# A change to a kernel

A Trainium2 kernel in raw Bass. Each change is traced through the code before it is run; then its result is given, and at the end why.

## The inputs

From the reference program:

~~~python
kernel_name = 'mk_gnn_preln_d4_gnn_r32_34ef06'
~~~

The reference program's inputs, by name, type and shape:

~~~text
x: float32 [3125, 256]
src: int32 [53125]
dst: int32 [53125]
edge_attr_4: float32 [53125, 4]
edge_attr_64: float32 [53125, 64]
L0_gnn_gamma: float32 [256]
L0_gnn_beta: float32 [256]
L0_gnn_W1: float32 [256, 256]
L0_gnn_a_src1: float32 [4, 64]
L0_gnn_a_dst1: float32 [4, 64]
L0_gnn_b1: float32 [256]
L0_gnn_W2: float32 [256, 256]
L0_gnn_a_src2: float32 [8, 32]
L0_gnn_a_dst2: float32 [8, 32]
L0_gnn_b2: float32 [256]
L0_gnn_Wu: float32 [512, 256]
L0_gnn_bu: float32 [256]
L1_gnn_mlp_w: float32 [5, 512, 256]
L1_gnn_mlp_b: float32 [5, 256]
L1_gnn_ew1: float32 [5, 1, 128]
L1_gnn_ew2: float32 [5, 3, 128]
L1_gnn_bn_g: float32 [5, 256]
L1_gnn_bn_b: float32 [5, 256]
L2_gnn_W: float32 [256, 256]
L2_gnn_b: float32 [256]
L3_gnn_W1: float32 [256, 576]
L3_gnn_b1: float32 [256]
L3_gnn_W2: float32 [256, 256]
L3_gnn_b2: float32 [256]
L3_gnn_W_ih: float32 [768, 256]
L3_gnn_b_ih: float32 [768]
L3_gnn_W_hh: float32 [768, 256]
L3_gnn_b_hh: float32 [768]
~~~

## The kernel

This version passes the check below. Parts that the changes do not touch are left out, as marked.

~~~python
from contextlib import ExitStack
import numpy as np
import concourse.bass as bass
from concourse import mybir
F32 = mybir.dt.float32
F16 = mybir.dt.float16
BF16 = mybir.dt.bfloat16
I32 = mybir.dt.int32
U32 = mybir.dt.uint32
ALU = mybir.AluOpType
ACT = mybir.ActivationFunctionType
AX = mybir.AxisListType
ET = mybir.EngineType
P = 128
N = 3125
NT = -(-N // P)
NP = NT * P
D = 256
E = 53125
CH = -(-E // P)
EP = CH * P
U = 4
GR = 128
NB = 4
S = GR * NB
GROUPS = S // U
CHX = CH + U
SL = 440
assert SL >= CH + NT - 1 and S >= CH + NT - 1 + NT * (U - 1) - (U - 1) and GROUPS % 4 == 0
# ... lines 30 to 36 stand in the diff
CT = GROUPS * CS
ROUNDS = GROUPS // 4
AT = 256
HALVES = 512
CARRY, AT_BITS = 512, 3
WIDE = 4 * CS * WD
# ... lines 43 to 49 stand in the diff
HW = 16
HD = 512
HEAD = HD // HW + 1
SUMS = HW * HEAD
ROW = SUMS + 4
HALF = ROW // 2
PLAN_CHUNKS = 34
ED = 64
PADSRC, PADDST = NP - 1, 4095
# ... lines 59 to 70 left out
PIECES = (0, 1) + tuple(range(PT, NT + 1, PT))
LAG = 3
LO = 2048.0
FEAT, FEAT_LO = NP - 64, NP - 32
# ... lines 75 to 79 left out
class Order:
    def __init__(self, engine, semaphore):
        self.engine, self.semaphore, self.base, self.n = engine, semaphore, 0, 0
    def did(self, instruction):
        instruction.then_inc(self.semaphore, 1)
        self.n += 1
        return self.n
    def need(self, n):
        self.engine.wait_ge(self.semaphore, self.base + n)
    def link(self, instruction):
        self.need(self.did(instruction))
    def skip(self, n):
        self.engine.nop().then_inc(self.semaphore, n)
        self.n += n
        return self.n
    def begin(self, per, first=0):
        self.start, self.per = self.base + self.n - first * per, per
    def enter(self, i):
        self.base, self.n = self.start + i * self.per, 0
    def leave(self, rounds):
        assert self.n == self.per, (self.n, self.per)
        self.base, self.n = self.start + rounds * self.per, 0
# ... lines 102 to 107 left out
def read_registers(nc, table, at, count, engine, top):
    _, values = nc.values_load_multi_w_load_instructions(
        table[0:1, bass.ds(at, count)], engines=[engine], min_val=0, max_val=top,
        skip_runtime_bounds_check_because="the table is clamped to this range when it is made")
    return values
def program(nc, a, out):
    top = ExitStack()
    with top:
# ... lines 116 to 127 left out
        def is_first(j):
            return isinstance(j, int) and j == 0
# ... lines 130 to 143 left out
        group_table = sb("group_table", [1, GROUPS], I32)
# ... lines 145 to 151 left out
        dinv_dram, dinv_out = dram("dinv_dram", [NP], F32), sem("dinv_out", True)
# ... lines 153 to 159 left out
        waits_passed = sem("waits_passed", True)
# ... lines 161 to 183 left out
        attr4_step = sb("attr4_step", [P, S, 4], F32, early)
# ... lines 185 to 190 left out
        count_dram = dram("count_dram", [NP, PITCH], F16)
# ... lines 192 to 196 left out
        with ExitStack() as ctx:
# ... lines 198 to 200 left out
            with nc.Block() as block:
                @block.sync
                def _(sp):
                    for rows, name, there in ((dst_raw, "dst", dst_in), (src_raw, "src", raw_in)):
                        sp.dma_start(rows[:], a[name][0:EP].rearrange("(b p e) -> p b e", b=KB, p=KP)).then_inc(there, 16)
                    sp.dma_start(next_raw[:].unsqueeze(2), a["dst"][P:P + EP].rearrange("(b p e) -> p b e", b=KB, p=KP)[:, :, 0:1]).then_inc(heads_in, 16)
# ... lines 207 to 226 left out
        def norm_vector(dve, name, source):
            order, var_ready, root_ready, scales_ready = (sem(name + x) for x in ("_order", "_var_ready", "_root_ready", "_scales_ready"))
# ... lines 229 to 269 left out
        def apply_tiles(source, target, ready):
            for t in range(NT):
                nc.scalar.activation(target[:, t, :], source[:, t, :], ACT.Relu, bias=shift[:, t:t + 1], scale=rstd[:, t:t + 1]).then_inc(ready, 1)
        with_acc = top.enter_context(ExitStack())
        acc = sb("acc", [P, NT, ROW], F32, with_acc)
# ... lines 275 to 281 left out
        with ExitStack() as ctx:
# ... lines 283 to 321 left out
            heads = acc[:, 16, 0:CH]
# ... lines 323 to 364 left out
            with nc.Block() as block:
                @block.gpsimd
                def _(pool):
# ... lines 368 to 370 left out
                    nc.gpsimd.iota(step_no_i, pattern=[[1, CT]], base=0, channel_multiplier=0).then_inc(iotas_made, 1)
                    nc.gpsimd.iota(iota_key_i[:], pattern=[[1, NT], [NT, WD]], base=0, channel_multiplier=0).then_inc(iotas_made, 1)
# ... lines 373 to 377 left out
                    for b in range(NB):
                        for rows, name in ((srcrow[:, b, :], "src"), (dstrow[:, b, :], "dst"),
                                           (attrrow[:, b].rearrange("p e c -> p (e c)"), "attr4")):
                            table = a[name].rearrange("(c e) -> c e", c=CHX) if name != "attr4" else \
# ... lines 382 to 470 left out
                def _(dve):
# ... lines 472 to 569 left out
                    flat = [KP, KB, P]
# ... lines 571 to 621 left out
                    flat = [GR, NB, P]
# ... lines 623 to 643 left out
                def _(act):
# ... lines 645 to 656 left out
                    for n in range(6):
                        at = slice(n % 2 * (CT // 2), (n % 2 + 1) * (CT // 2))
                        act.wait_ge(turned_ready, n + 1)
                        nc.scalar.copy((key_step, lo_step, window)[n // 2][:, at], turned[n % 4][0:(P, P, 1)[n // 2], 0:CT // 2]).then_inc(key_taken, 1)
        with ExitStack() as ctx:
# ... lines 662 to 768 left out
            with nc.Block() as block:
                @block.scalar
                def _(act):
                    for t in range(NT):
                        if t >= 2:
                            act.wait_ge(zT_ps, t - 1)
                        nc.scalar.activation(zs[:, t % 2, :], h0[:, t, :], ACT.Identity, bias=shift[:, t:t + 1],
                                             scale=rstd[:, t:t + 1]).then_inc(z_ready, 1)
# ... lines 777 to 797 left out
                def _(dve):
# ... lines 799 to 802 left out
                    for t in range(NT):
# ... lines 804 to 806 left out
                        own = acc[:, t, 0:SUMS].rearrange("p (h c) -> p h c", h=HW)
# ... lines 808 to 814 left out
                def _(sp):
                    sp.dma_start(dinv_dram.rearrange("(t p) -> p t", p=P), dinv[:]).then_inc(dinv_out, 16)
                    for t in range(NT):
                        sp.wait_ge(score_out, t + 1)
                        sp.dma_start(att_dram[t * P:(t + 1) * P, :], acc[:, t, :]).then_inc(rows_out, 16)
# ... lines 820 to 822 left out
        def rounds(engine, work):
            for k in range(4):
                work(k, k, 0)
            with engine.Fori(1, GROUPS // 4 - 1) as i:
                for k in range(4):
                    work(i * 4 + k, k, i)
            for k in range(4):
                work(GROUPS - 4 + k, k, GROUPS // 4 - 1)
        def within(j, ahead):
            return not isinstance(j, int) or j + ahead < GROUPS
        with ExitStack() as ctx:
# ... lines 834 to 836 left out
            with ExitStack() as inner:
                idx = [sb(f"idx{r}", [P, U], I32, inner) for r in range(4)]
                rows = [sb(f"rows{r}", [P, U, ROW], F32, inner) for r in range(4)]
# ... lines 840 to 851 left out
                taken = x_sb[:].bitcast(F16)
# ... lines 853 to 855 left out
                best = sb("best", [P, HW], F32, inner)
                fall = [sb(f"fall{q}", [P, HW], F32, inner) for q in range(2)]
                scale = [sb(f"scale{q}", [P, HW], F32, inner) for q in range(2)]
                p_out = ps("p_out", [P, 2, 512], F32, inner)
                counts = ps("counts", [P, CS * AT], F32, inner)
# ... lines 861 to 864 left out
                p_node = ps("p_node", [P, 512], F32, inner)
                p_top = p_node[:, 0:U * (HW + 1)].rearrange("p (u h) -> p u h", u=U)
                p_tab = p_node[:, P:P + 2 * U * HW].rearrange("p (u h) -> p u h", u=U)
# ... lines 868 to 878 stand in the diff
                    return rows[r][:, :, 0:SUMS].rearrange("p u (h c) -> p u h c", h=HW)[:, :, :, HEAD - 1]
                with nc.Block() as block:
                    @block.sync
                    def _(sp):
                        def work(g, k, i):
                            q = k % 2
                            if not (isinstance(g, int) and g < 2):
                                sp.wait_ge(run_ready, g - 1)
                                sp.wait_ge(hotT_ready, g - 1)
                                sp.nop().then_inc(waits_passed, 1)
                            for u in range(U):
                                sp.dma_start(pen[q][u * HW:(u + 1) * HW, :],
                                             pen_dram[bass.ds(g * (U * P) + u * P, P)].partition_broadcast(HW)).then_inc(rep_in[q], 16)
# ... lines 892 to 916 stand in the diff
                        def indices(g, r):
                            nc.scalar.copy(idx[r][:], src_step[:, bass.ds(g * U, U)]).then_inc(idx_ready, 1)
                        def take_scores(g, r, i):
                            act.wait_ge(rows_in[r], i * 64 + 64)
                            if not (isinstance(g, int) and g == 0):
                                act.wait_ge(turned_in, g)
# ... lines 923 to 929 stand in the diff
                                m = nc.scalar.activation(away[:, u, :], iota_row[:], ACT.Abs, bias=column(dl_step, g * U + u), scale=-1.0)
                            m.then_inc(away_ready, 1)
                            act.wait_ge(away_ready, g + 1)
                            nc.scalar.activation(hot[r][:], away[:], ACT.Relu, bias=1.0, scale=-1.0).then_inc(hot_ready, 1)
                        def node_hot(g, q, n):
                            act.wait_ge(rep_in[q], n * 80 + 80)
                            if not is_first(g):
                                act.wait_ge(tab_ready, g)
                            nc.scalar.activation(apart[:], dl_rep[q][:], ACT.Abs, bias=pidx[:, 0:1], scale=-1.0).then_inc(apart_ready, 1)
                            act.wait_ge(apart_ready, g + 1)
# ... lines 940 to 945 stand in the diff
                        def evacuate(b, n, r):
                            act.wait_ge(counted, n)
# ... lines 948 to 954 stand in the diff
                                           ).then_inc(evacuated, 1)
                        def work(j, k, i):
                            act.wait_ge(arg_ready, j + 1)
                            nc.scalar.activation(slots(k), zz[:], ACT.Exp).then_inc(weight_ready, 1)
                            if within(j, 2):
                                take_scores(j + 2, *after(k, i, 2))
                            if within(j, 1):
                                r, n = after(k, i, 1)
                                node_hot(j + 1, r % 2, n * 2 + r // 2)
                            if within(j, 2):
                                edge_hot(j + 2, (k + 2) % 4)
                            if within(j, 4):
                                indices(j + 4, k)
                            if within(j, 1):
                                rescale(j + 1, (k + 1) % 2)
                            evacuate(j, j + 1, i if k == 0 else None)
                            if isinstance(j, int) and j == 3:
                                act.wait_ge(blank_ready, 2)
                                act.dma_start(rec_dram[0:SL * P, :].rearrange("(p n r) c -> p n (r c)", p=P, r=BLANK),
                                              blank[:].rearrange("p r c -> p (r c)").unsqueeze(1).broadcast_to([P, SL // BLANK, BLANK * REC])
                                              ).then_inc(blank_out, 16)
# ... lines 976 to 983 left out
                        rounds(act, work)
                    @block.gpsimd
                    def _(pool):
                        def gather(r, u):
# ... lines 988 to 1001 stand in the diff
                            for u in range(U):
# ... lines 1003 to 1009 stand in the diff
                        def turn(g):
                            pe.wait_ge(scores_ready, g + 1)
                            if not is_first(g):
                                pe.wait_ge(rhs_ready, g)
                            pe.nop().then_inc(waits_passed, 1)
                            nc.tensor.transpose(p_in, scores[:], ident[:]).then_inc(turned_in, 1)
                        def turn_back(g):
                            pe.wait_ge(run_ready, g + 1)
                            if not is_first(g):
# ... lines 1019 to 1021 left out
                        def node_tops(g, r):
                            pe.wait_ge(rhs_ready, g + 1)
                            pe.wait_ge(hot_ready, g + 1)
                            if not is_first(g):
                                pe.wait_ge(arg_ready, g)
# ... lines 1027 to 1029 left out
                        def look_up(g, tile):
                            pe.wait_ge(hotT_ready, g + 1)
                            pe.wait_ge(hi_ready, g + 1)
                            if not is_first(g):
                                pe.wait_ge(arg_ready, g)
# ... lines 1035 to 1037 left out
                            m.then_inc(tab_ready, 1)
                        def add_up(j, k, u):
                            pe.wait_ge(msg_ready, j * U + u + 1)
                            if u == 0 and not is_first(j):
                                pe.wait_ge(added, j)
# ... lines 1043 to 1050 stand in the diff
                            if not is_first(j):
                                pe.wait_ge(evacuated, j)
                            for v in range(CS * AT // HALVES):
                                nc.tensor.matmul(counts[:, v * HALVES:(v + 1) * HALVES], ident16[:], nothing[:], start=True, stop=False,
                                                 skip_group_check=True)
                        def carry(at):
                            nc.tensor.matmul(counts[:, 0:WC].rearrange("p (k d) -> p k d", d=WD), ident16[:], taken[:, :, bass.ds(at, WD)],
# ... lines 1058 to 1061 left out
                        def work(j, k, tiles):
# ... lines 1063 to 1066 left out
                            (word,) = read_registers(nc, step_word, j, 1, ET.PE, 2 ** 24 - 1)
# ... lines 1068 to 1073 left out
                            pe.wait_ge(hots_ready, j + 1)
                            for v in range(CS):
                                m = count(q, v, at_word(word, v))
                            m.then_inc(counted, 1)
# ... lines 1078 to 1096 left out
                        def body(i, last):
                            tiles = read_registers(nc, group_table, i * 4 + 1, 3 if last else 4, ET.PE, NT - 1)
                            for k in range(4):
                                work(i * 4 + k, k, tiles)
                        pe.wait_ge(empty_ready, 1)
# ... lines 1102 to 1104 left out
                        look_up(0, read_registers(nc, group_table, 0, 1, ET.PE, NT - 1)[0])
                        turn(1)
                        body(0, False)
                        with pe.Fori(1, GROUPS // 4 - 1) as i:
                            body(i, False)
                        body(GROUPS // 4 - 1, True)
                    @block.vector
                    def _(dve):
# ... lines 1113 to 1115 left out
                        own_slots = acc[:, :, 0:SUMS].rearrange("p t (h c) -> p t h c", h=HW)[:, :, :, HEAD - 1]
                        o.link(TT(hi, own_slots, lo, ALU.add))
                        o.did(nc.vector.memset(own_slots, 1.0))
                        o.did(nc.vector.memset(acc[:, :, SUMS:], 0.0))
# ... lines 1120 to 1127 stand in the diff
                            nc.vector.tensor_tensor_scan(run[:], pen[q][:], p_in, -BIG, ALU.add, ALU.max).then_inc(run_ready, 1)
                        def run_ends(g):
                            grp = bass.ds(g * U, U)
                            dve.wait_ge(run_turned, g + 1)
                            TS(rhs[:, :, HW], last_step[:, grp], PRESENT, None, ALU.mult)
                            TT(rhs[:, :, 0:HW], p_run, last_step[:, grp].unsqueeze(2).broadcast_to([P, U, HW]), ALU.mult).then_inc(rhs_ready, 1)
# ... lines 1134 to 1136 left out
                        def node_max():
                            return TT(found[:], p_top[:, :, 0:HW], absent[:].unsqueeze(2).broadcast_to([P, U, HW]), ALU.add)
                        def group_max():
                            return nc.vector.tensor_reduce(best[:], found[:].rearrange("p u h -> p h u"), AX.X, ALU.max)
                        def with_own(tile):
                            return TT(best[:], best[:], flat(tab[:, bass.ds(tile, 1), 0:HW]), ALU.add)
# ... lines 1143 to 1146 left out
                        def falls(g, q, tile):
                            TT(fall[q][:], flat(tab[:, bass.ds(tile, 1), HW:]), best[:], ALU.subtract).then_inc(fall_ready, 1)
                        def new_top(g, tile):
                            dve.wait_ge(fall_ready, g + 1)
                            TT(flat(tab[:, bass.ds(tile, 1), HW:]), best[:], best[:], ALU.max).then_inc(hi_ready, 1)
                        def count_hots(g, q, first, last):
                            for v in range(first, last):
                                TS(lo_hot[q][:, v, :], iota_bf[:], column(lo_step, g * CS + v), None, ALU.is_equal)
                                one = TS(key_hot[q][:, v, :], iota_key[:], column(key_step, g * CS + v), None, ALU.is_equal)
                            if last == CS:
                                one.then_inc(hots_ready, 1)
                        def edge_places(k, i):
                            if k == 0:
                                return TS(own_tile[:], src_tile[:], column(iota_row, i), None, ALU.is_equal)
                            if k == 1:
                                return nc.vector.tensor_tensor_scan(run_place[:], own_tile[:], own_tile[:], column(offset, i), ALU.add, ALU.max)
                            if k == 2:
                                return TT(run_place[:], run_place[:], own_tile[:], ALU.mult)
                            return TT(place_sum[:], place_sum[:], run_place[:], ALU.add)
                        def weigh(j, k, u):
# ... lines 1167 to 1200 stand in the diff
                            weigh(j, k, 0)
                            if not ahead:
                                for u in range(1, U):
# ... lines 1204 to 1215 stand in the diff
                            o.need(n)
                            n = o.did(with_own(tile_after))
# ... lines 1218 to 1236 stand in the diff
                        o.link(no_edge(0))
                        o.link(node_max())
                        o.link(group_max())
# ... lines 1240 to 1243 left out
                        new_top(0, tile)
                        count_hots(0, 0, 0, CS)
                        run_up(1, 1, 0)
# ... lines 1247 to 1264 stand in the diff
            with ExitStack() as inner:
                den = sb("den", [P, NT, HW], F32, inner)
                val = sb("val", [P, 5, HD], F32, inner)
# ... lines 1268 to 1285 left out
                with nc.Block() as block:
# ... lines 1287 to 1362 left out
                    def _(pe):
# ... lines 1364 to 1390 left out
                        for part, n in ((p_val[0], 4), (p_val[1], 2)):
                            first = 0 if n == 4 else 2 * D
# ... lines 1393 to 1399 left out
        with ExitStack() as ctx:
# ... lines 1401 to 1465 left out
            (turned, rest_ready, high_ready, low_ready, sums, low_out, agg_ready, news, new_ready, chunk_used, scales_ready,
             var_ready, root_ready, bn_order, scaled, w_loaded, new_taken, top_loaded) = (sem("l_" + x) for x in (
# ... lines 1468 to 1474 left out
            def load_chunk(sp, l, i, q):
                sp.wait_ge(chunk_used, l * NC + i * 2 + q + 1)
                sp.nop().then_inc(waits_passed, 1)
# ... lines 1478 to 1511 left out
            with nc.Block() as block:
# ... lines 1513 to 1549 left out
                def _(pe):
                    pe.nop().then_inc(chunk_used, 2)
                    with pe.Fori(0, LAYERS) as l:
                        pe.wait_ge(w_loaded, l * 16)
                        for t in range(NT + LAG):
                            if t < NT:
                                if t in PIECES:
                                    pe.wait_ge(scaled, l * (len(PIECES) - 1) + PIECES.index(t) + 1)
# ... lines 1558 to 1580 left out
                def _(act):
                    act.nop().then_inc(new_ready, 2)
                    def take_new(l, c):
                        act.wait_ge(news, l * (2 * NC) + c * 2 + 2)
                        for m in range(2):
                            act.wait_ge(new_taken, l * (2 * NC) + c * 2 + m + 3)
                            act.nop().then_inc(waits_passed, 1)
                            nc.scalar.activation(hT[:, m, bass.ds(c * W, W)], node_sum[m][:], ACT.Relu,
                                                 bias=bn_tab[:, bass.ds(l, 1), 0, m]).then_inc(new_ready, 1)
                    def norm_piece(piece):
                        own = slice(PIECES[piece] * P, min(PIECES[piece + 1] * P, FEAT))
                        for m in range(2):
                            r = nc.scalar.activation(hT[:, m, own], hT[:, m, own], ACT.Relu, bias=bn_rs[:, 2, m:m + 1],
                                                     scale=bn_rs[:, 1, m:m + 1])
# ... lines 1595 to 1683 left out
        with ExitStack() as ctx:
# ... lines 1685 to 1690 left out
            rows = [sb(f"g_rows{q}", [P, NP], F16, ctx) for q in range(2)]
# ... lines 1692 to 1771 left out
            with nc.Block() as block:
# ... lines 1773 to 1793 left out
                def _(pe):
                    def work(t, q, i):
                        pe.wait_ge(rowsT_in[q], i * 16 + 16)
                        pe.wait_ge(x_added, t + 1)
                        for k in range(NT):
                            m = nc.tensor.matmul(p_conv[q % 2][:].rearrange("p n d -> p (n d)"), rowsT[q][:, k, :],
                                                 hw_parts[:, k].rearrange("p n d -> p (n d)"), start=(k == 0), stop=(k == NT - 1))
                        m.then_inc(conv_ready, 1)
# ... lines 1802 to 1804 left out
                def _(act):
# ... lines 1806 to 1814 left out
                    def work(t, q, i):
                        count_row(t + 1, (q + 1) % 2, i * 2 + (q + 1) // 2)
                        low_sums(t, q, i)
# ... lines 1818 to 1821 left out
                def _(dve):
                    dve.nop().then_inc(x_added, 2)
                    o = Order(dve, g_order)
                    def finish(t, q):
# ... lines 1826 to 1832 left out
                        own = x_sb[:, bass.ds(t, 1), :].rearrange("p o d -> p (o d)")
                        nc.vector.scalar_tensor_tensor(own, sum_sb[q][:], inv_deg[q][:, 0:1], own, ALU.mult, ALU.add).then_inc(x_added, 1)
                    def work(t, q, i):
                        o.enter(t)
                        finish(t, q % 2)
# ... lines 1838 to 1842 left out
        with ExitStack() as ctx:
# ... lines 1844 to 1850 left out
            with ExitStack() as inner:
                row_parts = sb("row_parts", [P, NT, 3, D], BF16, inner)
                attr_w = sb("attr_w", [P, D], F32, inner)
                with ExitStack() as inmost:
# ... lines 1855 to 1860 left out
                    applied, turned, taken, products, row_ready, col_ready, col_out, w_zero, high_ready, rest_ready, mid_ready = (
                        sem("m_" + x) for x in ("applied", "turned", "taken", "products", "row_ready", "col_ready", "col_out", "w_zero",
                                                "high_ready", "rest_ready", "mid_ready"))
                    with nc.Block() as block:
# ... lines 1865 to 1915 left out
                        def _(dve):
# ... lines 1917 to 1921 left out
                            for t in range(NT + 2):
# ... lines 1923 to 1927 left out
                                if 1 <= t <= NT:
                                    dve.wait_ge(high_ready, t)
                                    own = row_f[:, (t - 1) % 4, :]
# ... lines 1931 to 1961 left out
                with nc.Block() as block:
# ... lines 1963 to 1981 left out
                    def _(pool):
                        def gather(g, q):
                            pool.wait_ge(idx_ready, g + 3)
                            pool.wait_ge(pre_added, g + 1)
                            pool.nop().then_inc(waits_passed, 1)
                            for u in range(4):
                                nc.gpsimd.indirect_dma_start(
                                    col_rows[q][:, u, :], None, col_dram,
                                    bass.IndirectOffsetOnAxis(ap=idx[q][:, u:u + 1].bitcast(U32), axis=0)).then_inc(rows_in[q], 16)
# ... lines 1991 to 1995 left out
                    def _(pe):
# ... lines 1997 to 2007 left out
                        def products(g, q, i, tiles):
                            pe.wait_ge(turned_sb, g + 1)
                            pe.wait_ge(pre_added, g + 1)
                            for v in range(2):
                                for half in range(2):
                                    own = slice(half * ED, (half + 1) * ED)
# ... lines 2014 to 2124 left out
                        def work(g, q, i, tiles, slot, n):
                            choose(g + 2, q, i + 1, slot, n)
                            sum_parts(g + 1, 1 - q, i + q)
                            add_sums(g, q, tiles)
# ... lines 2129 to 2158 left out
            stored = sem("stored")
# ... lines 2160 to 2177 left out
                    def store(t, q, i):
                        pool.wait_ge(rows_ready, t + 1)
                        pool.nop().then_inc(waits_passed, 1)
                        pool.dma_start(out[bass.ds(t * P, P), :], x_sb[:, bass.ds(t, 1), :].rearrange("p o d -> p (o d)")).then_inc(stored, 16)
# ... lines 2182 to 2195 left out
                    def work(t, q, i):
                        if not (isinstance(t, int) and t == NT - 1):
                            pe.wait_ge(copies, t + 1)
                            turn(t + 1, 1 - q)
                        pe.wait_ge(slot_ready, t + 1)
                        pe.wait_ge(rz_ready, t)
                        pe.wait_ge(tanh_in, t)
                        for k in range(2):
                            nc.tensor.matmul(p_rz[q][:], hslot[q][:, k, :], wh[:, k, 0:2 * D], start=(k == 0), stop=False)
                        for k in range(2):
                            nc.tensor.matmul(p_n[q][:, D:], hslot[q][:, k, :], wh[:, k, 2 * D:], start=(k == 0), stop=(k == 1))
                        pe.wait_ge(copies, t + 2)
                        for k in range(2):
                            nc.tensor.matmul(p_rz[q][:], aggT[q][:, k, :], wi[:, k, 0:2 * D], start=False, stop=(k == 1))
                        for k in range(2):
                            r = nc.tensor.matmul(p_n[q][:, 0:D], aggT[q][:, k, :], wi[:, k, 2 * D:], start=(k == 0), stop=(k == 1))
                        r.then_inc(gates_ps, 1)
# ... lines 2213 to 2222 left out
                    def work(t, q, i):
                        left = NT - t if isinstance(t, int) else NT
                        if left > 1:
                            take_sums(t + 1, 1 - q)
                        act.wait_ge(rz_ready, t + 2)
                        nc.scalar.activation(gates[q][:], gates[q][:], ACT.Sigmoid).then_inc(rz_done, 1)
                        if left > 2:
                            take_state(t + 2, q)
                        act.wait_ge(tanh_in, t + 2)
                        nc.scalar.activation(cand[q][:, 0:D], cand[q][:, 0:D], ACT.Tanh).then_inc(tanh_done, 1)
# ... lines 2233 to 2244 left out
                    def work(t, q, i):
                        o.enter(t)
                        left = NT - t if isinstance(t, int) else NT
                        if left > 2:
                            dve.wait_ge(turns, t + 1)
                            copy_sums(t + 2, q)
                        o.did(STT(gates[q][:], b2[:, 0:2 * D], column(degsrc, t), bh[:, 0:2 * D], ALU.mult, ALU.add))
                        o.did(STT(cand[q][:, 0:D], b2[:, 2 * D:], column(degsrc, t), bi[:, 2 * D:], ALU.mult, ALU.add))
                        dve.wait_ge(gates_ps, t + 2)
                        o.need(o.n)
                        TT(gates[q][:], p_rz[q][:], gates[q][:], ALU.add).then_inc(rz_ready, 1)
                        TT(cand[q][:, 0:D], p_n[q][:, 0:D], cand[q][:, 0:D], ALU.add)
                        o.link(TT(cand[q][:, D:], p_n[q][:, D:], bh[:, 2 * D:], ALU.add))
                        dve.wait_ge(rz_done, t + 1)
                        o.link(TT(cand[q][:, D:], cand[q][:, D:], gates[q][:, 0:D], ALU.mult))
                        TT(cand[q][:, 0:D], cand[q][:, 0:D], cand[q][:, D:], ALU.add).then_inc(tanh_in, 1)
                        dve.wait_ge(tanh_done, t + 1)
                        own = x_sb[:, bass.ds(t, 1), :].rearrange("p o d -> p (o d)")
                        o.did(TT(own, own, cand[q][:, 0:D], ALU.add))
                        o.link(TT(cand[q][:, D:], h3[:, bass.ds(t, 1), :].rearrange("p o d -> p (o d)"), cand[q][:, 0:D], ALU.subtract))
                        o.link(TT(cand[q][:, D:], cand[q][:, D:], gates[q][:, D:], ALU.mult))
                        TT(own, own, cand[q][:, D:], ALU.add).then_inc(rows_ready, 1)
# ... lines 2267 to 2286 left out
    def padded(array, rows, fill=0):
# ... lines 2288 to 2307 left out
~~~

## The check

Each version is built for the chip and then run in the instruction-level simulator with its race detector on. The run must end, and the outputs must be finite and agree with the reference within bounds. A version can fail by a data race, a semaphore race, a deadlock, NaN or inf, wrong values, a read of memory that it has not written, or a refusal by the build. The simulator fills memory that was never written with NaN and refuses most reads of bytes that still belong to an earlier tile.

## Change 1, to the kernel above

~~~diff
--- before.py
+++ after.py
@@ -30,7 +30,8 @@
 KB = 4
 KP = CH // KB
 PRESENT = 2.0 ** 100
-PER = 11
+PER = 10
+PIECE = (0, 7, 13, 19, 25)
 WD = 10
 WC = WD * NT
 CS = 6
@@ -43,7 +44,7 @@
 PITCH = 3584
 TENTH, TENTH_BITS = 3277, 15
 assert KP * KB == CH and WC <= AT and WIDE + WD <= AT and CT % 2 == 0 and CT // 2 <= 512
-assert CT >= CH + -(-NP // WD) and (CT - CH + 1) * WD <= PITCH and 4096 * TENTH < 2 ** 24
+assert CT >= CH + -(-NP // WD) and (CT - CH - 4 * CS + 1) * WD + AT <= PITCH and PIECE[-1] == NT and 4096 * TENTH < 2 ** 24
 HJ = 425
 HP = E // HJ
 HB = 17
@@ -868,11 +869,11 @@
                 rows_in = [sem(f"a_rows_in{r}") for r in range(4)]
                 rep_in = [sem(f"a_rep_in{q}") for q in range(2)]
                 (idx_ready, scores_ready, turned_in, run_ready, run_turned, rhs_ready, hot_ready, away_ready, tops, fall_ready, hi_ready,
-                 scale_ready, hotT_ready, tab_ready, arg_ready, weight_ready, msg_ready, sums_ready, added,
+                 scale_ready, hotT_ready, tab_ready, arg_ready, weight_ready, msg_ready, summed, scaled, added,
                  hots_ready, counted, evacuated, empty_ready, x_out, stored, apart_ready, g_order) = (sem("a_" + x) for x in (
                      "idx_ready", "scores_ready", "turned_in", "run_ready", "run_turned", "rhs_ready", "hot_ready", "away_ready", "tops",
                      "fall_ready", "hi_ready", "scale_ready", "hotT_ready", "tab_ready", "arg_ready", "weight_ready", "msg_ready",
-                     "sums_ready", "added", "hots_ready", "counted", "evacuated", "empty_ready", "x_out", "stored", "apart_ready", "order"))
+                     "summed", "scaled", "added", "hots_ready", "counted", "evacuated", "empty_ready", "x_out", "stored", "apart_ready", "order"))
                 def heads(ap):
                     return ap.rearrange("p (h c) -> p h c", h=HW)
                 def slots(r):
@@ -892,25 +893,33 @@
                             sp.dma_start(dl_rep[q][:], dl_dram[bass.ds(g * U, U), :].partition_broadcast(P)).then_inc(rep_in[q], 16)
                             if isinstance(g, int) and g == 1:
                                 sp.dma_start(x_dram, x_sb[:]).then_inc(x_out, 16)
-                            if k == 3 and not is_first(i):
-                                store(i - 1, i)
-                        def store(r, i):
-                            sp.wait_ge(evacuated, i * 4)
+                            if not (isinstance(i, int) and i < 2):
+                                store(i - 2, PIECE[k], PIECE[k + 1], i * 64 + (k * 16 - 112))
+                        def store(r, first, last, before):
+                            sp.wait_ge(evacuated, r * 4 + 4)
                             sp.nop().then_inc(waits_passed, 1)
-                            sp.wait_ge(stored, i * 16)
+                            sp.wait_ge(stored, before)
                             sp.nop().then_inc(waits_passed, 1)
                             table = store_table[:].rearrange("o r v -> o (r v)")
-                            (to,) = read_registers(nc, table, r * 2, 1, ET.SP, PITCH - WIDE)
+                            (to,) = read_registers(nc, table, r * 2, 1, ET.SP, PITCH - AT)
                             (side,) = read_registers(nc, table, r * 2 + 1, 1, ET.SP, AT)
-                            sp.dma_start(count_dram.rearrange("(k p) n -> p k n", p=P)[:, :, bass.ds(to, WIDE)],
-                                         taken[:, :, bass.ds(side, WIDE)]).then_inc(stored, 16)
+                            sp.dma_start(count_dram.rearrange("(k p) n -> p k n", p=P)[:, first:last, bass.ds(to, AT)],
+                                         taken[:, first:last, bass.ds(side, AT)]).then_inc(stored, 16)
                         sp.nop().then_inc(stored, 16)
-                        rounds(sp, work)
+                        for i in range(2):
+                            for k in range(4):
+                                work(i * 4 + k, k, i)
+                        with sp.Fori(2, ROUNDS - 1) as i:
+                            for k in range(4):
+                                work(i * 4 + k, k, i)
+                        for k in range(4):
+                            work(GROUPS - 4 + k, k, ROUNDS - 1)
                         sp.dma_start(wu[:], a["Wu"].rearrange("(k p) d -> p k d", k=4)).then_inc(c_in, 16)
                         for name, w in (("b1", slice(0, 256)), ("b2", slice(256, HD)), ("bu", slice(HD, HD + D))):
                             sp.dma_start(brow[:, w], a[name].partition_broadcast(P)).then_inc(c_in, 16)
-                        store(ROUNDS - 1, ROUNDS)
-                        sp.wait_ge(stored, ROUNDS * 16 + 16)
+                        for r in range(ROUNDS - 2, ROUNDS):
+                            store(r, 0, NT, (ROUNDS - 2) * 64 + (r - ROUNDS + 2) * 16 + 16)
+                        sp.wait_ge(stored, (ROUNDS - 2) * 64 + 48)
                         sp.dma_start(x_sb[:], x_dram).then_inc(x_back, 16)
                     @block.scalar
                     def _(act):
@@ -923,7 +932,7 @@
                             nc.scalar.copy(scores[:].rearrange("p (u h) -> p u h", u=U), slots(r)).then_inc(scores_ready, 1)
                         def edge_hot(g, r):
                             if not (isinstance(g, int) and g < 4):
-                                act.wait_ge(sums_ready, g - 3)
+                                act.wait_ge(summed, (g - 3) * U)
                             if not (isinstance(g, int) and g == 0):
                                 act.wait_ge(hot_ready, g)
                             for u in range(U):
@@ -940,6 +949,8 @@
                             nc.scalar.activation(hotT[:], apart[:], ACT.Relu, bias=1.0, scale=-1.0).then_inc(hotT_ready, 1)
                         def rescale(g, q):
                             act.wait_ge(fall_ready, g + 1)
+                            if not (isinstance(g, int) and g < 2):
+                                act.wait_ge(scaled, g - 1)
                             nc.scalar.activation(scale[q][:], fall[q][:], ACT.Exp).then_inc(scale_ready, 1)
                         def after(k, i, n):
                             return (k + n) % 4, i + (k + n) // 4
@@ -948,7 +959,7 @@
                             if is_first(b):
                                 act.wait_ge(empty_ready, 2)
                             if r is not None and not is_first(r):
-                                act.wait_ge(stored, r * 16)
+                                act.wait_ge(stored, r * 64 - 48)
                             (at,) = read_registers(nc, take_table[:].rearrange("o r k -> o (r k)"), b, 1, ET.Activation, HALVES - CS * WD)
                             nc.scalar.copy(taken[:, :, bass.ds(at, CS * WD)].rearrange("p k (v d) -> p v k d", v=CS),
                                            counts[:].rearrange("p (v c) -> p v c", v=CS)[:, :, 0:WC].rearrange("p v (k d) -> p v k d", d=WD)
@@ -988,14 +999,27 @@
                             nc.gpsimd.indirect_dma_start(
                                 rows[r][:, u, :], None, att_dram,
                                 bass.IndirectOffsetOnAxis(ap=idx[r][:, u:u + 1].bitcast(U32), axis=0)).then_inc(rows_in[r], 16)
-                        def work(j, k, i):
+                        def work(j, k, tiles):
                             if within(j, 3):
                                 pool.wait_ge(idx_ready, j + 4)
-                                if not is_first(j):
-                                    pool.wait_ge(sums_ready, j)
+                                for u in range(U):
+                                    if not is_first(j):
+                                        pool.wait_ge(summed, j * U - (U - 1 - u))
+                                    pool.nop().then_inc(waits_passed, 1)
+                                    gather((k + 3) % 4, u)
+                            scale_sums(j, k % 2, tiles[k])
+                        def scale_sums(j, q, tile):
+                            pool.wait_ge(scale_ready, j + 1)
+                            pool.nop().then_inc(waits_passed, 1)
+                            if not is_first(j):
+                                pool.wait_ge(added, j)
                                 pool.nop().then_inc(waits_passed, 1)
-                                for u in range(U):
-                                    gather((k + 3) % 4, u)
+                            own = heads(acc[:, bass.ds(tile, 1), 0:SUMS].rearrange("p o s -> p (o s)"))
+                            nc.gpsimd.tensor_tensor(own, own, scale[q][:].unsqueeze(2).broadcast_to([P, HW, HEAD]), ALU.mult).then_inc(scaled, 1)
+                        def body(i):
+                            tiles = read_registers(nc, group_table, i * 4, 4, ET.Pool, NT - 1)
+                            for k in range(4):
+                                work(i * 4 + k, k, tiles)
                         nc.gpsimd.memset(nothing[:], 0.0).then_inc(empty_ready, 1)
                         for g in range(3):
                             pool.wait_ge(idx_ready, g + 1)
@@ -1003,7 +1027,10 @@
                                 gather(g, u)
                         pool.wait_ge(x_out, 16)
                         nc.gpsimd.memset(x_sb[:], 0.0).then_inc(empty_ready, 1)
-                        rounds(pool, work)
+                        body(0)
+                        with pool.Fori(1, ROUNDS - 1) as i:
+                            body(i)
+                        body(ROUNDS - 1)
                         pool.wait_ge(blank_out, 16)
                     @block.tensor
                     def _(pe):
@@ -1043,8 +1070,7 @@
                             for side in range(2):
                                 m = nc.tensor.matmul(p_out[:, side, 0:HALF], hot[k][:, u, :], rows[k][:, u, side * HALF:(side + 1) * HALF],
                                                      start=(u == 0), stop=(u == U - 1))
-                            if u == U - 1:
-                                m.then_inc(sums_ready, 1)
+                            m.then_inc(summed, 1)
                         def clear(j):
                             if isinstance(j, int) and j == 1:
                                 pe.wait_ge(empty_ready, 2)
@@ -1120,8 +1146,6 @@
                         o.link(STT(hi, hi, 0.2, hi, ALU.mult, ALU.max))
                         def flat(ap):
                             return ap.rearrange("p o s -> p (o s)")
-                        def over(ap, n):
-                            return ap.unsqueeze(2).broadcast_to([P, HW, n])
                         def run_up(g, q, i):
                             dve.wait_ge(rep_in[q], i * 80 + 80)
                             dve.wait_ge(turned_in, g + 1)
@@ -1167,34 +1191,33 @@
                             row = heads(rows[k][:, u, 0:SUMS])
                             TT(row[:, :, 0:HEAD - 1], row[:, :, 0:HEAD - 1], row[:, :, HEAD - 1:].broadcast_to([P, HW, HEAD - 1]),
                                ALU.mult).then_inc(msg_ready, 1)
-                        def scale_sums(j, q, tile):
-                            dve.wait_ge(scale_ready, j + 1)
-                            if not is_first(j):
-                                dve.wait_ge(added, j)
-                            own = heads(flat(acc[:, bass.ds(tile, 1), 0:SUMS]))
-                            return o.did(TT(own, own, over(scale[q][:], HEAD), ALU.mult))
                         def add_sums(j, tile):
-                            dve.wait_ge(sums_ready, j + 1)
+                            dve.wait_ge(scaled, j + 1)
+                            dve.wait_ge(summed, j * U + U)
                             own = flat(acc[:, bass.ds(tile, 1), :]).rearrange("p (s n) -> p s n", s=2)
                             TT(own, own, p_out[:, :, 0:HALF], ALU.add).then_inc(added, 1)
-                        def work(j, k, i, tile_before, tile_after):
+                        def work(j, k, i, tile_before, tile_after, places):
                             o.enter(j)
                             q = k % 2
                             before, ahead = not is_first(j), within(j, 1)
                             dve.wait_ge(rows_in[k], i * 64 + 64)
                             dve.wait_ge(tab_ready, j + 1)
                             n = o.did(TT(zz[:], p_tab[:, :, 0:HW], slots(k), ALU.add))
+                            TT(rows[k][:, :, SUMS:], attr4_step[:, bass.ds(j * U, U), :], rows[k][:, :, SUMS:], ALU.mult)
                             o.need(n)
                             n = o.did(STT(zz[:], zz[:], 0.2, zz[:], ALU.mult, ALU.max))
+                            if ahead:
+                                if before:
+                                    dve.wait_ge(counted, j)
+                                count_hots(j + 1, 1 - q, 0, 1)
                             o.need(n)
                             n = o.did(TT(zz[:], zz[:], p_tab[:, :, HW:], ALU.subtract))
-                            TT(rows[k][:, :, SUMS:], attr4_step[:, bass.ds(j * U, U), :], rows[k][:, :, SUMS:], ALU.mult)
+                            if ahead:
+                                count_hots(j + 1, 1 - q, 1, 2)
                             o.need(n)
                             TS(zz[:], zz[:], 0.0, None, ALU.min).then_inc(arg_ready, 1)
-                            n = scale_sums(j - 1, 1 - q, tile_before) if before else o.skip(1)
                             if ahead:
                                 run_ends(j + 1)
-                            o.need(n)
                             if before:
                                 add_sums(j - 1, tile_before)
                             dve.wait_ge(weight_ready, j + 1)
@@ -1204,12 +1227,10 @@
                                     weigh(j, k, u)
                                 return
                             n = o.did(no_edge(j + 1))
-                            if before:
-                                dve.wait_ge(counted, j)
-                            count_hots(j + 1, 1 - q, 0, 1)
+                            count_hots(j + 1, 1 - q, 2, 3)
                             o.need(n)
                             n = o.did(node_max())
-                            count_hots(j + 1, 1 - q, 1, 2)
+                            count_hots(j + 1, 1 - q, 3, 4)
                             o.need(n)
                             n = o.did(group_max())
                             weigh(j, k, 1)
@@ -1218,19 +1239,19 @@
                             weigh(j, k, 2)
                             o.need(n)
                             n = o.did(bent())
-                            o.did(edge_places(k, i))
+                            if places:
+                                o.did(edge_places(k, i))
                             o.need(n)
                             n = o.did(top_of(tile_after))
-                            count_hots(j + 1, 1 - q, 2, 3)
+                            count_hots(j + 1, 1 - q, 4, 5)
                             o.need(n)
                             falls(j + 1, 1 - q, tile_after)
-                            count_hots(j + 1, 1 - q, 3, 4)
                             new_top(j + 1, tile_after)
                             weigh(j, k, 3)
-                            count_hots(j + 1, 1 - q, 4, CS)
+                            count_hots(j + 1, 1 - q, 5, CS)
                             if within(j, 2):
                                 run_up(j + 2, q, (i + (k + 2) // 4) * 2 + (k + 2) % 4 // 2)
-                            assert o.n == PER
+                            assert o.n == PER - (not places)
                         tile = read_registers(nc, group_table, 0, 1, ET.DVE, NT - 1)[0]
                         run_up(0, 0, 0)
                         run_ends(0)
@@ -1247,18 +1268,20 @@
                         o.begin(PER)
                         tiles = (None, *read_registers(nc, group_table, 0, 5, ET.DVE, NT - 1))
                         for k in range(4):
-                            work(k, k, 0, tiles[k], tiles[k + 2])
-                        with dve.Fori(1, GROUPS // 4 - 1) as i:
-                            tiles = read_registers(nc, group_table, i * 4 - 1, 6, ET.DVE, NT - 1)
-                            for k in range(4):
-                                work(i * 4 + k, k, i, tiles[k], tiles[k + 2])
+                            work(k, k, 0, tiles[k], tiles[k + 2], True)
+                        for first, last, places in ((1, NT, True), (NT, ROUNDS - 1, False)):
+                            if not places:
+                                o.leave(first * 4)
+                                o.begin(PER - 1, first * 4)
+                            with dve.Fori(first, last) as i:
+                                tiles = read_registers(nc, group_table, i * 4 - 1, 6, ET.DVE, NT - 1)
+                                for k in range(4):
+                                    work(i * 4 + k, k, i, tiles[k], tiles[k + 2], places)
                         tiles = (*read_registers(nc, group_table, GROUPS - 5, 5, ET.DVE, NT - 1), None)
                         for k in range(4):
-                            work(GROUPS - 4 + k, k, GROUPS // 4 - 1, tiles[k], tiles[k + 2])
+                            work(GROUPS - 4 + k, k, GROUPS // 4 - 1, tiles[k], tiles[k + 2], False)
                         o.need(o.n)
                         tile = tiles[4]
-                        n = scale_sums(GROUPS - 1, 1, tile)
-                        o.need(n)
                         add_sums(GROUPS - 1, tile)
                         dve.wait_ge(added, GROUPS)
                         nc.vector.tensor_copy(F_sb[:], acc[:, :, SUMS:].rearrange("p t c -> p c t"))
~~~

### Trace

1. Hunks, in order.
- Constants: `PER` goes from 11 to 10, `PIECE` is new, and the assert bounds the wider store.
- Semaphores: `sums_ready` becomes `summed`, and `scaled` is new.
- SP: `store` moves to round i-2, in four pieces of 256 columns. Its `stored` counts change and the loop starts at 2.
- ACT: `edge_hot` waits on `summed`, `rescale` on `scaled`, and `evacuate` on new `stored` counts.
- Pool: each gather u gets its own wait. `scale_sums` on `acc` moves here, with `group_table` reads and a new `body`.
- PE: every u increments `summed`.
- DVE: `over` and `scale_sums` go, `add_sums` waits on `scaled`, and `count_hots` and the attr product move. `edge_places` stops after 25 rounds, with a second `Order` span.

2. Constants. NT=25, CH=416, CS=6, CT=768, GROUPS=128, ROUNDS=32, WIDE=240, AT=256.
The assert gives (768-416-24+1)*10+256 = 3546 <= 3584, and `PIECE[-1]` is 25.
The destination maximum is 3328+256 = 3584. `taken` is `x_sb` seen as F16, 512 columns, so side 256+256 = 512 fits.
The table's own construction is left out; the assert's bound puts the largest start at 3290, below 3328.

3. `stored` counts. SP gives 16 first, then 16 per piece.
At i=2, k=0, `i * 64 + (k * 16 - 112)` is 16; at k=3 it is 64 = 16+48. At i=3, k=0 it is 80 = 16+64. At i=31, k=3 it is 1920 = 16+29*64+48.
The tail waits 1936 for r=30 and 1952 for r=31, then 1968 = 16+1920+32. Each wait equals everything issued so far, so no two stores share a partial count.

4. Does ACT overwrite `taken` under a store? `evacuate` at k=0 of round i waits 64i-48 = 16+64(i-1), all pieces of stores 0 to i-2.
For i=1 that is 16. For i=31 it is 1936, which SP issues by the end of its round 31. The two-round reuse distance is kept.

5. Can that wait deadlock? The last piece of store i-2 sits in SP group 4i+3, behind `run_ready` and `hotT_ready` >= 4i+2.
`run_up(4i+1)` is in DVE work 4i-1. `node_hot(4i+1)` is in ACT work 4i, ahead of `evacuate(4i)`. The store itself needs `evacuated` >= 4i-4, which is earlier still. No cycle forms.

6. Do the 16 extra columns corrupt counts? Store r writes to+240..to+255 before any later round has written them, and stores are serialized.
A round has 24 steps of at most one 10-column advance, so the next start is at most to+240, and its 256 columns cover the extras. The Pool memset of `x_sb`, ordered by `empty_ready`, initializes all of `taken`.
The table construction is left out. The side limit AT and the 512-column buffer suggest halves at 0 and 256, which keep the wider read off the other half.

7. Pool gathers. For j=1, u=0 the wait is 4-3 = 1; for u=3 it is 4. In general `j * U - (U - 1 - u)` is 4(j-1)+u+1, the end of `add_up(j-1,u)`.
The gather fills slot (j+3)%4 = (j-1)%4 at that u. Could someone still use that row? ACT's score copy and Exp over all u, and DVE's zz and attr product over all u, precede `msg_ready` of the first u. `weigh` touches only its own u and precedes its matmul. The matmul completes before `summed`. The row is free.

8. Pool multiply. Both operands, `acc` and `scale`, are F32 in SBUF, so the no-PSUM rule for GpSimd in the Trainium skill is not touched. The shapes are [P,16,33] throughout.
`tiles[k]` is `group_table[i*4+k]`, the tile of group j, and DVE's `tiles[k]` for `add_sums(j-1)` is the tile of j-1.
Scale j waits `added` >= j, and add j waits `scaled` >= j+1 and `summed` >= 4j+4. That alternates every pair, including repeats of one tile. The two Pool multiplies have a DVE add between them, and each lane stays in its own partition, so no Q7 core reads another's bytes.

9. First scale against DVE's memsets of `acc`: they are `did` before the linked instructions leading to `falls(0)`. Then `fall_ready`, ACT and `scale_ready` reach Pool. Closed by `pool.wait_ge(scale_ready, j + 1)`.

10. DVE lost its `scale_ready` wait. Does `falls(j+1)` overwrite a live `fall[1-q]`? Its reader is `rescale(j-1)`. `add_sums(j-1)` waits `scaled` >= j, and Pool incremented that only after `scale_ready` >= j. Covered.
In the other direction, `rescale(g)` overwrites `scale[q]` after `scaled` >= g-1, which is scale g-2 complete.

11. Wait cycle over engines. Pool scale j needs matmuls of j-1, `rescale(j)` from ACT work j-1, and `add_sums(j-1)` from DVE work j. DVE asks for `scaled` >= j+1 only in work j+1. Pool's gather for j+3 sits ahead of scale j but needs only `weigh(j-1,3)`. PE's first `add_up(j)` needs `added` >= j, produced before DVE's wait on weight j. Progress continues.
At the end, work 127 skips gathers and still scales, giving 128 for the last `add_sums`.

12. `edge_hot(g)` waits 4(g-3), the end of group g-4, which used the same `hot[r]`. `p_out` is read only after all four u, and rewritten only after `added`.

13. `count_hots`: ranges 0-1, 1-2, 2-3, 3-4, 4-5, 5-6 cover CS=6. The `counted` wait now stands before `arg_ready`. Does PE need arg j to finish count j-1? The shown count needs `hots_ready` j, and `clear` needs `evacuated` j-1; both come from earlier works. Parts of PE's work are left out, but the shown prerequisites of its other helpers for that work also come from DVE or ACT work j-1 or before. No cycle is visible.

14. zz still has a `need` between each dependent pair. The attr product follows the `rows_in` wait and precedes `msg_ready`.

15. `Order`: three zz, no_edge, node_max, group_max, with_own, bent, edge_places and top_of make 10, or 9 without places. After rounds 1 to 24, `leave(100)` sees n=10 and sets base to start+1000. `begin(9, 100)` sets start to base-900, and `enter(100)` returns to that base. The last works use start+124*9 on. Group 127 returns with n=3, and `o.need(o.n)` matches.

16. Is dropping places from round 25 safe? `own_tile` tests `src_tile` against i, and the node tiles end at 24. Later rounds multiplied by zero and added zero, so `place_sum` is unchanged.

17. Weighing: no hunk leaves an open fault. The riskiest new access is Pool's in-place multiply of `acc` beside DVE's add, closed by `pool.wait_ge(added, j)` and `dve.wait_ge(scaled, j + 1)`. Next is the 256-column store, whose table lines are left out. What remains is any unseen user of `over` or `sums_ready`, and the unseen table. The forecast is a pass.

Verdict before the run: it passes the check (chance of passing: 85 in 100).

### Result

The version passed the check. It also gave the right result on a Trainium2 chip.

## Why change 1 passed

A near version failed with a data race:

~~~text
RaceCondition: Single-core race (core 0)
READ(best) without proper synchronization with prior op WRITE(best) which is DVE instruction #3848, but this READ is only synchronized with DVE instructions through #3846.
Prior Instruction I-5666 : DVE TensorScalarPtr wait:S[a_order]>=R[DVE_tmp_5663] out=[dt.float32@best_set:[[16, 128], [1, 16]]] in=[dt.float32@best_set:[[16, 128], [1, 16]], 0.2, dt.float32@best_set:[[16, 128], [1, 16]]] op0=AluOpType.mult reverse0=False op1=AluOpType.max reverse1=False apply_transpose=False is_tensor_scalar_addr=False is_scalar_tensor_tensor=True is_tensor_tensor_scan=False negate_second_output=False  update:S[a_order]++1
[cut]
~~~

From that version to this one:

~~~diff
--- before.py
+++ after.py
@@ -1242,6 +1242,4 @@
                             if places:
                                 o.did(edge_places(k, i))
-                            else:
-                                o.skip(1)
                             o.need(n)
                             n = o.did(top_of(tile_after))
@@ -1254,5 +1252,5 @@
                             if within(j, 2):
                                 run_up(j + 2, q, (i + (k + 2) // 4) * 2 + (k + 2) % 4 // 2)
-                            assert o.n == PER
+                            assert o.n == PER - (not places)
                         tile = read_registers(nc, group_table, 0, 1, ET.DVE, NT - 1)[0]
                         run_up(0, 0, 0)
@@ -1273,4 +1271,7 @@
                             work(k, k, 0, tiles[k], tiles[k + 2], True)
                         for first, last, places in ((1, NT, True), (NT, ROUNDS - 1, False)):
+                            if not places:
+                                o.leave(first * 4)
+                                o.begin(PER - 1, first * 4)
                             with dve.Fori(first, last) as i:
                                 tiles = read_registers(nc, group_table, i * 4 - 1, 6, ET.DVE, NT - 1)
~~~

It could most easily break at `o.need(n)` between `bent()` and `top_of(tile_after)`, in the rounds without `edge_places`. There n is the `a_order` count that `n = o.did(bent())` takes.

The near version ran `o.skip(1)` in those rounds. That is `self.engine.nop().then_inc(self.semaphore, n)`, placed before the wait on bent's count. The nop could supply the increment that the wait wanted while bent was still in flight.

The message fits. I-5666 multiplies `best` by 0.2, takes the max, updates `a_order`, and is DVE instruction #3848. The read is ordered only through #3846. The reader is likely `top_of`; its body and that of `bent` are not printed.

This version has no nop there, so the wait takes bent's own increment. The counts still close: `assert o.n == PER - (not places)` allows nine, and `o.leave(first * 4)` with `o.begin(PER - 1, first * 4)` re-bases them (1000, then -900, then +900). In the rounds with places, the later increment comes from a DVE engine instruction, not from a nop.

The deciding rule is in the Trainium skill's page on PSUM: a nop waits only for earlier instructions to be dispatched, so its increment is no completion signal. The message confirms that the checker applies it. The near version on a chip: not run.

The trace in hindsight. The forecast was right. Step 15 decided the counts: 10, or 9 without places, and bases that meet at group 100. It never asked which increment can meet `o.need(n)` after `bent()`, the place where the near version raced. Step 17 ranked the Pool multiply first instead.

Step 11 is false in "needs only `weigh(j-1,3)`": the gather also has `pool.wait_ge(idx_ready, j + 4)`, likely met by `indices` in ACT work j-1, and `add_up` of j-1 also waits on `added`. No cycle follows.

Step 6 rested on unseen tables and left the last store's 16 extra columns uncovered; step 13 rested on partly unseen PE work, and step 16 on the unseen `offset` table. The pass settles these, and the unseen users of `over` and `sums_ready`, for the tested inputs.

To carry over. When a conditional instruction that counts on an order semaphore is dropped, check whether a nop stands in for its increment ahead of a wait on an earlier instruction's count; also recount each loop span and its re-based start.
